# A change to a kernel

A Trainium2 kernel in raw Bass. Each change is traced through the code before it is run; then its result is given, and at the end why.

## The inputs

From the reference program:

~~~python
kernel_name = 'mk_decoder_preln_d2_seqx_r4_c74ec9'
~~~

The reference program's inputs, by name, type and shape:

~~~text
x: float32 [32, 112, 256]
ctx_768: float32 [32, 375, 192]
L0_attn_W_qk: float32 [256, 1024]
L0_attn_b_qk: float32 [1024]
L0_attn_W_v: float32 [256, 512]
L0_attn_b_v: float32 [512]
L0_attn_W_out: float32 [512, 256]
L0_attn_b_out: float32 [256]
L0_attn_ln_gamma: float32 [256]
L0_attn_ln_beta: float32 [256]
L0_xattn_Wq: float32 [256, 256]
L0_xattn_bq: float32 [256]
L0_xattn_Wk: float32 [256, 192]
L0_xattn_bk: float32 [256]
L0_xattn_Wv: float32 [256, 192]
L0_xattn_bv: float32 [256]
L0_xattn_Wo: float32 [256, 256]
L0_xattn_bo: float32 [256]
L0_ffn_gate_w: float32 [256, 8]
L0_ffn_gate_b: float32 [8]
L0_ffn_w1: float32 [8, 256, 1024]
L0_ffn_b1: float32 [8, 1024]
L0_ffn_w2: float32 [8, 1024, 256]
L0_ffn_b2: float32 [8, 256]
L1_attn_ln_g: float32 [256]
L1_attn_ln_b: float32 [256]
L1_attn_W_in: float32 [256, 1152]
L1_attn_b_in: float32 [1152]
L1_attn_W_out: float32 [512, 256]
L1_attn_b_out: float32 [256]
L1_attn_gamma_q: float32 [128]
L1_attn_beta_q: float32 [128]
L1_attn_gamma_k: float32 [128]
L1_attn_beta_k: float32 [128]
L1_xattn_norm_g: float32 [256]
L1_xattn_norm_b: float32 [256]
L1_xattn_tnorm_g: float32 [192]
L1_xattn_tnorm_b: float32 [192]
L1_xattn_Wq: float32 [256, 256]
L1_xattn_bq: float32 [256]
L1_xattn_Wk: float32 [192, 256]
L1_xattn_bk: float32 [256]
L1_xattn_Wv: float32 [192, 256]
L1_xattn_bv: float32 [256]
L1_ffn_router_w: float32 [8, 256]
L1_ffn_w1: float32 [8, 256, 512]
L1_ffn_w2: float32 [8, 512, 256]
~~~

## The kernel

This version passes the check below. Parts that the changes do not touch are left out, as marked.

~~~python
from contextlib import ExitStack
import numpy as np
import concourse.bass as bass
from concourse import mybir
ALU = mybir.AluOpType
ACT = mybir.ActivationFunctionType
F32 = mybir.dt.float32
AX_X = mybir.AxisListType.X
P = 128
EPS = 1e-5
GROUP = 4
ONE = 1
TWO = 2
LAST_STAGE = 7
def wide(ap, axis, n):
    shape = list(ap.shape)
    shape[axis] = n
    return ap.broadcast_to(shape)
class Parts:
    pass
class Chain:
    def __init__(self, eng, sem, before=0, length=None):
        self.eng, self.sem, self.before, self.length, self.n = eng, sem, before, length, 0
# ... lines 24 to 27 left out
    def close(self):
        assert self.length == self.n, (self.length, self.n)
def decoder(nc, d, out):
    B, T, D = d["x"].shape
    NG = B // GROUP
    GT = GROUP * T
    KD = D // P
    NKV = d["ctx_768"].shape[1]
    DC = d["ctx_768"].shape[2]
    KB = 125
    NJ = NKV // KB
    C1 = DC - P
    XH, XD = 16, D // 16
    XU = 4
    SU = XH // XU
    HALF = P // 2
    AH, AD = 8, 64
    E = 8
    SLOTS = 2 * P
    HALVES = (2 * B * T - E) // P + E
    PAIRED = HALVES // 2
    NT = PAIRED + E // 2
    ctx = ExitStack()
    with ctx:
        def sb(name, shape, dt=F32):
            return ctx.enter_context(nc.sbuf_tensor(name, shape, dt))
        stage_sems = []
        def sem(name):
            stage_sems.append(nc.alloc_semaphore(name=name))
            return stage_sems[-1]
        counts = []
        def count(name, start=ONE):
            counts.append((sem(name), start))
            return counts[-1][0]
# ... lines 62 to 70 left out
        psum = ctx.enter_context(nc.psum_tensor("banks", [P, 8, 512], F32))
        bank = [psum[:, i, :] for i in range(8)]
# ... lines 73 to 108 left out
        early = ctx.enter_context(ExitStack())
        def first_stage(name, shape):
            return early.enter_context(nc.sbuf_tensor(name, shape, F32))
# ... lines 112 to 121 left out
        XP = 4
        x_loaded = [sem(f"x_loaded{i}") for i in range(XP)]
# ... lines 124 to 184 left out
        with nc.Block() as block:
            @block.sync
            def _(sp):
                per = B // XP
                for i in range(XP):
                    sp.dma_start(x[:, i * per:(i + 1) * per, :],
                                 d["x"][i * per:(i + 1) * per].rearrange("b t d -> t b d")).then_inc(x_loaded[i], 16)
                for dst, src in setup_loads:
                    sp.dma_start(dst, src, allow_slow_non_contiguous=True).then_inc(loads, 16)
                for dst, src in later_loads:
                    sp.dma_start(dst, src, allow_slow_non_contiguous=True).then_inc(later, 16)
            @block.gpsimd
            def _(pool):
                made = Chain(pool, const_ready)
                made(pool.memset(ident[:], 0.0))
                made(pool.affine_select(out=ident[:], in_=ident[:], compare_op=ALU.not_equal, fill=1.0,
                                        base=0, pattern=[[-1, P]], channel_multiplier=1))
                for n in range(2):
                    wt = xa[n]
                    made(pool.memset(wt.wk[C1:P, 1, :], 0.0))
                    made(pool.memset(wt.wv[C1:P, 1, :], 0.0))
            @block.vector
            def _(dve):
                for b in range(B):
                    if b % (B // XP) == 0:
                        dve.wait_ge(x_loaded[b // (B // XP)], 16)
                    residual_stats(dve, b)
                dve.wait_ge(fold_ps, 1)
                dve.tensor_tensor(w.bo[:], w.bo[:], bank[0][0:T, 0:D], ALU.add)
                dve.tensor_tensor(xa[0].post[:], xa[0].post[:], bank[3][0:T, 0:D], ALU.add)
            @block.tensor
            def _(pe):
                pe.wait_ge(loads, 16 * len(setup_loads))
                for k in range(4):
                    pe.matmul(bank[0][0:T, 0:D], wide(w.bv[:, k:k + 1], 1, T), w.o[:, k, :],
                              start=(k == 0), stop=(k == 3))
                for k in range(KD):
                    last = pe.matmul(bank[3][0:T, 0:D], wide(xa[0].bv[:, k:k + 1], 1, T), xa[0].wo[:, k, :],
                                     start=(k == 0), stop=(k == KD - 1))
                last.then_inc(fold_ps, 1)
# ... lines 225 to 277 left out
        def rows_by_head(act, by_head, ps, rows_ready):
            for n in range(2):
                turned = ps[0:1, n * D:(n + 1) * D].rearrange("o (p h d) -> o h d p", h=2, d=XD)
# ... lines 281 to 309 left out
        def make_rstd_dve(dve, chain, std_ready, std_asked, stats, rs, tmp, double, six=None, width=D):
# ... lines 311 to 314 left out
            dve.sem_inc(std_asked, 1)
# ... lines 316 to 324 left out
        env = Parts()
        env.nc, env.d, env.B, env.T, env.D, env.NG, env.GT, env.KD = (
            nc, d, B, T, D, NG, GT, KD)
        env.NKV, env.DC, env.KB, env.NJ, env.C1, env.XH, env.XD, env.AH = (
            NKV, DC, KB, NJ, C1, XH, XD, AH)
        env.AD, env.E, env.bank, env.x, env.mv, env.rstd, env.ident, env.norm_tmp = (
            AD, E, bank, x, mv, rstd, ident, norm_tmp)
        env.stat6, env.scratch, env.w, env.xa, env.sem, env.count, env.start_counts = (
            stat6, scratch, w, xa, sem, count, start_counts)
        env.psum, env.XU, env.SU, env.HALF = psum, XU, SU, HALF
        env.residual_stats, env.make_rstd_dve, env.make_rstd_act = (
            residual_stats, make_rstd_dve, make_rstd_act)
# ... lines 337 to 351 stand in the diff
        for stage in stages[:LAST_STAGE]:
            stage(env)
# ... lines 354 to 365 stand in the diff
    UNITS = GROUP * 2
    HU = H // 2
    SCORE = (bank[0], bank[1])
    TURNED, PV, OT, Y = bank[2], bank[3], bank[6], bank[7]
# ... lines 370 to 375 left out
    with ExitStack() as st:
        def sb(name, shape):
            return st.enter_context(nc.sbuf_tensor(name, shape, F32))
# ... lines 379 to 383 left out
        xn = sb("sa_xn", [T, GROUP, D])
# ... lines 385 to 395 left out
        count, flag = e.count, sem
        std_asked, std_ready = flag("sa_std_asked"), flag("sa_std_ready")
        pre = flag("sa_pre")
        xn_ready = count("sa_xn_ready")
        xT_ps = count("sa_xT_ps")
        xT_ready = count("sa_xT_ready")
# ... lines 402 to 425 left out
        with nc.Block() as block:
            @block.sync
            def _(sp):
                for b in range(B):
                    sp.wait_ge(c_read, ONE + least(b - CROWS + 1))
                    rows_of = e.d["ctx_768"][b].rearrange("(j p) c -> p j c", p=e.KB)
                    for at in (slice(0, R16), slice(R16, e.KB)):
                        sp.dma_start(crows[at, b % CROWS], rows_of[at]).then_inc(c_loaded[b % CROWS], 16)
            @block.tensor
            def _(pe):
                def job(g, r, j, n):
                    to = JOB[n % 2]
                    if j == "xT":
                        pe.wait_ge(xn_ready, ONE + g * GROUP + GROUP)
# ... lines 440 to 444 left out
                    if j in ("q", "k"):
                        wt, done, ready, to = (w.q, q_ps, q_ready, JOB[0]) if j == "q" else \
                                              (w.k, k_ps, k_ready, JOB[1])
                        if n == 0:
                            pe.wait_ge(xT_ready, ONE + g * KD + KD)
# ... lines 450 to 667 left out
        HALF = 2.0 ** -0.5
# ... lines 669 to 674 left out
            def _(pool):
                e.fold_wide(pool, wide_ready)
            @block.tensor
            def _(pe):
                e.fold_pe(pe, wide_ready)
                e.bias_rows(pe, 0, bank[2], rows_ps)
                pe.wait_ge(rows_ready, 4)
                e.bias_cols(pe, rows, bank[3], cols_ps)
# ... lines 683 to 724 left out
def context_writer(e, layer, first, n, tag, sb):
    nc, sem, bank, ident, d = e.nc, e.sem, e.bank, e.ident, e.d
    H, HD, KB, NJ, NKV, DC, C1, VH = e.XH, e.XD, e.KB, e.NJ, e.NKV, e.DC, e.C1, e.VH
    D = e.D
# ... lines 729 to 737 left out
    halves = sb(tag + "halves", [P, 2, 2, 2, NKV + 1], F32R)
# ... lines 739 to 772 left out
    def sync(sp):
        sp.wait_ge(preset, PRESETS)
        for i in range(min(n, LOADS)):
            load(sp, i)
        done = LOADS
        for i in range(n):
            if layer == 1:
                while done < min(n, i + 2 + LOADS):
                    load(sp, done)
                    done += 1
            store(sp, i)
            if layer == 0 and i + LOADS < n:
                load(sp, i + LOADS)
    def stored(sp):
        for r in range(2):
            sp.wait_ge(k_stored[r], 16 * ((n + 1 - r) // 2))
            sp.wait_ge(v_stored[r], 16 * ((n + 1 - r) // 2))
# ... lines 790 to 797 left out
    def project(pe, i):
# ... lines 799 to 808 left out
        for js, to, done, ready in ((range(2), V01[i % 2], v01_ps, v01_ready),
                                    (range(2, NJ), V2[i % 2], v2_ps, v2_ready)):
            pe.wait_ge(ready, ONE + least(i - 1))
            for j in js:
                at = j % 2 * D
# ... lines 814 to 817 left out
    def tensor(pe, i):
        if layer == 1:
            if i == 0:
                turn(pe, 0)
            if i + 1 < n:
                turn(pe, i + 1)
        project(pe, i)
    def all_read(pe):
        pe.wait_ge(k_low, ONE + 2 * n)
        pe.wait_ge(v01_ready, ONE + n)
        pe.wait_ge(v2_ready, ONE + n)
# ... lines 829 to 852 left out
    def presets(dve):
        dve.memset(v[:], 0.0).then_inc(preset, 1)
        dve.wait_ge(preset, 1)
        dve.memset(v[:, :, :, :, HD:VH], 1.0).then_inc(preset, 1)
        for r in range(2):
            dve.tensor_scalar(halves[:, r, :, :, NKV], ident[:, 0:4].rearrange("p (m l) -> p m l", l=2),
                              0.0, None, ALU.mult).then_inc(preset, 1)
        if layer == 0:
            dve.memset(ctxT[C1:P, :, 1, :], 0.0).then_inc(preset, 1)
        else:
            dve.memset(cnat[:, :, :, DC:CW], 0.0).then_inc(preset, 1)
    def norm(dve, i):
        r = i % LOADS
        dve.wait_ge(ctx_loaded[r], 32 * (i // LOADS) + 32)
        for j in range(NJ):
            row = (first + i) * NJ + j
# ... lines 869 to 887 left out
    c.sync, c.stored, c.tensor, c.all_read = sync, stored, tensor, all_read
    c.scalar, c.presets, c.vector = scalar, presets, vector
    return c
def project_context(e):
    nc, sem, bank = e.nc, e.sem, e.bank
    B = e.B
    with ExitStack() as st:
        def sb(name, shape, dt=F32):
            return st.enter_context(nc.sbuf_tensor(name, shape, dt))
# ... lines 897 to 905 left out
            def _(sp):
                c.sync(sp)
                c.stored(sp)
            @block.tensor
            def _(pe):
                for i in range(B):
                    c.tensor(pe, i)
                    if i == HEADS:
                        pe.wait_ge(fold_chain, e.FOLDS)
                        e.bias_rows(pe, 1, bank[0], rows_ps)
                    if i == COLS:
                        pe.wait_ge(rows_ready, 4)
                        e.bias_cols(pe, rows, bank[1], cols_ps)
            @block.scalar
            def _(act):
                for i in range(B):
                    c.scalar(act, i)
                    if i == ASK:
                        e.make_rstd_act(act, c_std, c_asked, ctmp)
                    if i == HEADS:
                        act.wait_ge(fold_chain, e.FOLDS)
                        e.weights_by_head(act, 1)
                        act.wait_ge(rows_ps, 1)
                        e.rows_by_head(act, rows, bank[0], rows_ready)
                    if i == COLS:
                        act.wait_ge(cols_ps, 1)
                        e.bias_by_head(act, 1, bank[1])
            @block.vector
            def _(dve):
                c.presets(dve)
                for i in range(B):
                    c.vector(dve, i)
                    if i == ASK:
                        chain = Chain(dve, c_chain)
                        e.make_rstd_dve(dve, chain, c_std, c_asked, e.cmv, e.crstd[:], ctmp, False, e.cstat, e.DC)
                        e.fold_dve(dve, fold_chain)
def cross_attention(e, layer):
    nc, sem, psum, bank, x, mv, rstd, ident, d = e.nc, e.sem, e.psum, e.bank, e.x, e.mv, e.rstd, e.ident, e.d
    T, D, B, NG, KD, H, HD = e.T, e.D, e.B, e.NG, e.KD, e.XH, e.XD
    KB, NJ, NKV = e.KB, e.NJ, e.NKV
    HU, SU, HALF = e.XU, e.SU, e.HALF
# ... lines 947 to 951 left out
    SS = SU * NJ
    VW, VH = P // HU, e.VH
# ... lines 954 to 957 left out
    RING = 4
# ... lines 959 to 961 left out
    with ExitStack() as st:
        def sb(name, shape, dt=F32):
            return st.enter_context(nc.sbuf_tensor(n_ + name, shape, dt))
        def count(name):
            return e.count(n_ + name)
        def flag(name):
            return sem(n_ + name)
        xn = sb("xn", [T, D])
# ... lines 970 to 985 left out
        zeroed, made = flag("zeroed"), flag("made")
# ... lines 987 to 989 left out
        xn_ready, xT_ps, xT_ready = count("xn_ready"), count("xT_ps"), count("xT_ready")
# ... lines 991 to 1004 left out
        with nc.Block() as block:
            @block.sync
            def _(sp):
                def load_keys(g, s, half):
# ... lines 1009 to 1013 left out
                    for h in range(2):
                        for again in range(2):
                            at = h * HALF + again * 2 * HD
# ... lines 1017 to 1030 left out
                def load_query(g, s):
# ... lines 1032 to 1034 left out
                    for h in range(2):
                        for l in range(2):
                            for again in range(2):
                                at = h * HALF + (2 * l + again) * HD
# ... lines 1039 to 1060 left out
            def _(pe):
# ... lines 1062 to 1111 left out
                def values(g, u):
# ... lines 1113 to 1117 left out
                    for c in range(NJ):
                        for j in range(HU):
                            at = (c * H + q * HU + j) * VH
# ... lines 1121 to 1145 left out
                def group(g, is_first, last):
                    for i in range(NU * NJ):
                        u, c = divmod(i, NJ)
                        s, at = divmod(i, SS)
# ... lines 1150 to 1180 left out
            def _(act):
                e.make_rstd_act(act, std_ready, std_asked, e.norm_tmp)
                def copy_xT(g, s):
# ... lines 1184 to 1186 left out
                    act.activation(xnT[:].rearrange("p k t -> p (k t)"), JOB[:, 0:KD * T],
                                   ACT.Copy).then_inc(xT_ready, 1)
# ... lines 1189 to 1204 left out
                def group(g, is_first, last):
                    for i in range(NU * NJ):
                        u, c = divmod(i, NJ)
                        s, at = divmod(i, SS)
# ... lines 1209 to 1225 left out
            def _(pool):
                def make_diag(g, u):
                    pool.wait_ge(max_done, ONE + g * (2 * NU) + 2 * (u + 1))
                    pool.wait_ge(st_ps, ONE + since(g, NU * NJ, NJ * (u - RING + 1)))
                    pool.tensor_tensor(diag[:, u % RING], wide(ident[0:T, 0:T].unsqueeze(1), 1, HU),
                                      wide(mx[:, u % RING, :].unsqueeze(2), 2, T), ALU.mult).then_inc(diag_ready, 1)
                def add_post(g, s):
                    b = g * GROUP + s
                    pool.wait_ge(xn_ready, ONE + b + 1)
# ... lines 1235 to 1256 left out
            def _(dve):
                dve.memset(v[:, :, VROW:], 0.0).then_inc(made, 1)
                chain = Chain(dve, pre)
                e.make_rstd_dve(dve, chain, std_ready, std_asked, mv, rstd[:], e.norm_tmp, layer == 1, e.stat6)
                dve.tensor_scalar(ones[:], ident[0:T, 0:KB], 0.0, 1.0, ALU.mult, ALU.add).then_inc(made, 1)
                def norm_x(g, s):
                    b = g * GROUP + s
                    dve.wait_ge(xT_ps, ONE + b)
                    dve.tensor_scalar(xn[:], x[:, b, :], mv[:, b, 0:1], rstd[:, bass.ds(b, 1)],
                                      ALU.subtract, ALU.mult).then_inc(xn_ready, 1)
                def split_q(g, s):
# ... lines 1268 to 1270 left out
                    dve.tensor_tensor(q_all[:], JOB[:, 0:KD * T].rearrange("p (m t) -> p m t", t=T),
                                      wide(a.bq[:].unsqueeze(2), 2, T), ALU.add).then_inc(q_ready, 1)
# ... lines 1273 to 1305 left out
                def group(g, is_first, last):
                    for i in range(NU * NJ):
                        u, c = divmod(i, NJ)
                        s, at = divmod(i, SS)
# ... lines 1310 to 1333 left out
def experts(e, layer):
    nc, sem, bank, x, mv, rstd, ident, d = e.nc, e.sem, e.bank, e.x, e.mv, e.rstd, e.ident, e.d
    T, D, B, NG, GT, KD, E = e.T, e.D, e.B, e.NG, e.GT, e.KD, e.E
    n_ = f"f{layer}_"
    w1_d, w2_d = d[f"L{layer}_ffn_w1"], d[f"L{layer}_ffn_w2"]
    FF = w1_d.shape[2]
    NF = FF // P
    BIG = 3.0e38
    SLOTS = e.SLOTS
# ... lines 1343 to 1349 stand in the diff
        def count(name, start=ONE):
# ... lines 1351 to 1358 stand in the diff
        xn_ready, xT_ps, xT_ready = count("xn_ready"), count("xT_ps"), count("xT_ready")
# ... lines 1360 to 1369 stand in the diff
            logit = tmp("logit", [T, B, E])
            iota_i = tmp("iota_i", [T, NI], mybir.dt.int32)
            iota = tmp("iota", [T, NI])
            before = tmp("before", [T, T])
            ones = tmp("ones", [T, T])
            t0, one1, one2 = tmp("t0", [T, B, E]), tmp("one1", [T, B, E]), tmp("one2", [T, B, E])
            both = tmp("both", [T, B, E])
            num = tmp("num", [T, B, E])
            run = tmp("run", [T, 2, B, E])
            top = tmp("top", [T, 6, B])
            steps = tmp("steps", [T, E, STEPS])
            tiles = tmp("tiles", [T, 2, E])
            tend = tmp("tend", [T, 2, 2, E])
            jump = tmp("jump", [T, E])
# ... lines 1384 to 1390 stand in the diff
            with nc.Block() as block:
                @block.sync
                def _(sp):
                    gate = d["L0_ffn_gate_w"] if layer == 0 else d["router_T"]
                    with nc.allow_non_contiguous_dma(reason="eight columns of the gate"):
# ... lines 1396 to 1411 stand in the diff
                    made(pool.iota(iota_i[:], pattern=[[1, NI]], base=0, channel_multiplier=0))
                    made(pool.memset(ones[:], 1.0))
# ... lines 1414 to 1421 stand in the diff
                    def turn_in(g):
                        pe.wait_ge(xn_ready, ONE + g * GROUP + GROUP)
                        if g >= 2:
                            pe.wait_ge(xT_ready, ONE + (g - 1) * KD)
# ... lines 1426 to 1430 left out
                    def gate(g):
                        pe.wait_ge(xT_ready, ONE + (g + 1) * KD)
# ... lines 1433 to 1441 left out
                    for g in range(NG):
                        if g + 1 < NG:
                            turn_in(g + 1)
                        gate(g)
                    pe.wait_ge(chosen, 1)
                    pe.wait_ge(const_made, 4)
# ... lines 1448 to 1453 stand in the diff
                    for g in range(NG):
                        for k in range(KD):
                            act.wait_ge(xT_ps, ONE + g * KD + k + 1)
                            if g >= 2:
                                act.wait_ge(logit_ps, ONE + g - 1)
                            act.activation(xTg[:, g % 2, k, :], bank[g % 2 * KD + k][:, 0:GT], ACT.Copy)\
                               .then_inc(xT_ready, 1)
                    act.wait_ge(exp_asked, 1)
                    act.activation(top[:, 2, :], top[:, 2, :], ACT.Exp).then_inc(exp_done, 1)
                @block.vector
                def _(dve):
# ... lines 1465 to 1467 left out
                    def normed(g):
                        for s in range(GROUP):
                            b = g * GROUP + s
                            dve.tensor_scalar(xn[:, b, :], x[:, b, :], mv[:, b, 0:1], rstd[:, b:b + 1],
                                              ALU.subtract, ALU.mult).then_inc(xn_ready, 1)
# ... lines 1473 to 1481 left out
                    normed(0)
                    normed(1)
                    for g in range(NG):
                        if g + 2 < NG:
# ... lines 1486 to 1494 stand in the diff
                    def first_of_max(values, value, index, onehot):
                        link(dve.tensor_reduce(top[:, value, :], values, AX_X, ALU.max))
                        link(dve.tensor_tensor(t0[:], values, over_experts(value), ALU.is_equal))
                        link(dve.tensor_scalar(t0[:], t0[:], -float(E), float(E), ALU.mult, ALU.add))
                        link(dve.tensor_tensor(t0[:], t0[:], iw, ALU.add))
                        link(dve.tensor_reduce(top[:, index, :], t0[:], AX_X, ALU.min))
                        link(dve.tensor_tensor(onehot[:], iw, over_experts(index), ALU.is_equal))
# ... lines 1502 to 1506 left out
                    dve.sem_inc(chosen, 1)
                    link(dve.tensor_tensor(top[:, 2, :], top[:, 3, :], top[:, 0, :], ALU.subtract))
                    dve.sem_inc(exp_asked, 1)
# ... lines 1510 to 1516 left out
                    at, step = 0, 1
                    while step < B:
# ... lines 1519 to 1521 left out
                        at, step = 1 - at, 2 * step
# ... lines 1523 to 1556 left out
                    link(dve.tensor_tensor(num[:], run[:, at], num[:], ALU.subtract))
                    nf = num[:].rearrange("t b n -> t (b n)")
                    link(dve.tensor_tensor(nf, nf, bank[6][0:T, 0:B * E], ALU.add))
                    link(dve.tensor_tensor(far[:], num[:], wide(pairs.unsqueeze(1), 1, B), ALU.is_ge))
                    link(dve.tensor_tensor(far[:], far[:], wide(jump[:].unsqueeze(1), 1, B), ALU.mult))
                    link(dve.tensor_tensor(num[:], num[:], wide(single.unsqueeze(1), 1, B), ALU.add))
                    link(dve.tensor_tensor(num[:], num[:], far[:], ALU.add))
# ... lines 1564 to 1570 stand in the diff
        x_slots = tile_sb("x_slots", [P, 2, NS, D])
        xT = tile_sb("xT", [P, 2, KD, SLOTS])
        w1 = tile_sb("w1", [P, 2, KD, FF])
        w2 = tile_sb("w2", [P, 2, NF, D])
        b1 = tile_sb("b1", [P, 2, NF])
# ... lines 1576 to 1594 stand in the diff
                for r in range(2):
                    tile(i * 2 + r, i, r)
            for n in range((PAIRED - 1) // 2 * 2, NT):
# ... lines 1598 to 1625 stand in the diff
                    sp.wait_ge(y_ready, TWO + n - 1)
                    expert = sp.value_load(owner[0:1, bass.ds(n, 1)], min_val=0, max_val=E - 1)
                    one = bass.ds(expert, 1)
                    sp.dma_start(w1[:, r], w1_d[one].rearrange("o (k p) f -> p (o k) f", p=P))\
                      .then_inc(w_loaded[r], 16)
                    sp.dma_start(w2[:, r], w2_d[one].rearrange("o (k p) n -> p (o k) n", p=P))\
                      .then_inc(w_loaded[r], 16)
                    if layer == 0:
# ... lines 1634 to 1661 stand in the diff
                            at = (k * NS + j) * P
                            last = pe.transpose(bank[0][:, at:at + P], x_slots[:, r, j, k * P:(k + 1) * P],
                                                ident[:])
                    last.then_inc(turned, 1)
                def tile(n, i, r):
                    width = halves(n) * P
# ... lines 1668 to 1675 left out
                    if after(n, i, r):
                        turn(*after(n, i, r))
                    pe.wait_ge(y_ready, TWO + n - 1)
                    for j in range(halves(n)):
                        for f in range(NF):
                            if j == 0:
                                pe.wait_ge(h_raw if layer == 0 else h_ready, ONE + n * NF + f + 1)
# ... lines 1683 to 1692 stand in the diff
            def _(act):
                def copy_xT(n, i, r):
                    act.wait_ge(turned, TWO + n + 1)
                    width = halves(n) * P
                    act.activation(xT[:, r, :, 0:width],
                                   bank[0][:, 0:KD * SLOTS].rearrange("p (k s) -> p k s", s=SLOTS)[:, :, 0:width],
                                   ACT.Copy).then_inc(xT_copied, 1)
                def tile(n, i, r):
                    width = halves(n) * P
                    for f in range(NF):
                        act.wait_ge(up_ps, ONE + n * NF + f + 1)
                        act.wait_ge(down_ps, ONE + n)
                        if layer == 0:
                            act.activation(hT[:, f, 0:width], bank[1 + f % 3][:, 0:width], ACT.Gelu,
                                           bias=b1[:, r, f:f + 1]).then_inc(h_raw, 1)
                        else:
# ... lines 1709 to 1717 stand in the diff
            def _(dve):
                def tile(n, i, r):
                    width = halves(n) * P
                    if layer == 1:
                        for f in range(NF):
# ... lines 1723 to 1726 left out
                    dve.wait_ge(y_free, TWO + n - 1)
                    for j in range(halves(n)):
                        ps = bank[4 + 2 * r + j][:, 0:D]
                        if layer == 0:
                            last = dve.tensor_tensor(y[:, r, j, :], ps, b2[:, r, :], ALU.add)
# ... lines 1732 to 1750 stand in the diff
                @block.sync
                def _(sp):
                    late.sync(sp)
# ... lines 1754 to 1793 stand in the diff
    EE = 512
    NE = EE // P
    with ExitStack() as st:
        def sb(name, shape):
            return st.enter_context(nc.sbuf_tensor("ga_" + name, shape, F32))
        def count(name):
            return e.count("ga_" + name)
        def flag(name):
            return sem("ga_" + name)
        rstd1 = sb("rstd1", [T, B])
        xn = sb("xn", [T, GROUP, D])
# ... lines 1805 to 1813 left out
        xn_ready, xT_ps, xT_ready = count("xn_ready"), count("xT_ps"), count("xT_ready")
# ... lines 1815 to 1824 left out
        with nc.Block() as block:
            @block.tensor
            def _(pe):
                def turn_in(g):
                    pe.wait_ge(xn_ready, ONE + g * GROUP + GROUP)
# ... lines 1830 to 1840 left out
                def base(g):
                    pe.wait_ge(xT_ready, ONE + g * KD + KD)
# ... lines 1843 to 1855 left out
                def scores(g):
                    pe.wait_ge(qk_ready, ONE + g * 2 + 2)
                    for s in range(GROUP):
                        at = slice(s * T, (s + 1) * T)
                        last = pe.matmul(bank[3][0:T, at], kT[:, at], qT[:, at], start=True, stop=True)
                    last.then_inc(a_ps, 1)
                def attend(g):
                    pe.wait_ge(a_ready, ONE + g + 1)
                    pe.wait_ge(v_ready, ONE + g * GROUP + GROUP)
                    for m in range(NE):
                        if m >= 2:
                            pe.wait_ge(u_ready, ONE + g * NE + m + 1)
                        for s in range(GROUP):
                            at = slice(s * T, (s + 1) * T)
# ... lines 1870 to 1913 left out
            def _(act):
                e.make_rstd_act(act, std1, asked1, e.norm_tmp)
                e.make_rstd_act(act, std2, asked2, e.norm_tmp)
                def copy_xT(g):
                    for k in range(KD):
# ... lines 1919 to 1921 left out
                        act.activation(xnT[:, g % 2, k, :], bank[k][:, 0:GT], ACT.Copy).then_inc(xT_ready, 1)
                def silu_z(g):
                    act.wait_ge(z_ps, ONE + g + 1)
                    act.wait_ge(qk_ready, ONE + g * 2)
                    act.activation(zT[:], bank[2][:, 0:GT], ACT.Silu, bias=w.b_in_u[:, 8:9]).then_inc(z_ready, 1)
# ... lines 1927 to 1934 left out
                def relu(g):
                    act.wait_ge(a_ps, ONE + g + 1)
                    act.wait_ge(av_ps, ONE + g * NE)
                    act.activation(aT[:], bank[3][0:T, 0:GT], ACT.Relu, scale=1.0 / T).then_inc(a_relu, 1)
# ... lines 1939 to 1958 left out
            def _(pool):
                for g in range(NG):
                    pool.wait_ge(xn1_ready, ONE + g * GROUP + GROUP)
                    pool.tensor_tensor(xn1[:], xn1[:], wide(w.b_out[:].unsqueeze(1), 1, GROUP), ALU.add)\
                        .then_inc(xn1_based, 1)
# ... lines 1964 to 2055 left out
~~~

## The check

Each version is built for the chip and then run in the instruction-level simulator with its race detector on. The run must end, and the outputs must be finite and agree with the reference within bounds. A version can fail by a data race, a semaphore race, a deadlock, NaN or inf, wrong values, a read of memory that it has not written, or a refusal by the build. The simulator fills memory that was never written with NaN and refuses most reads of bytes that still belong to an earlier tile. The race detector takes semaphore waits and drains, with what follows from them, as order. Queue order serves between TensorE's matmuls and transposes, except in the row-tile case below; on another engine it does not order a compute instruction's write after an earlier compute instruction's read, whatever the distance. It also counts as data races, when nothing orders them, two engines on one PSUM bank and 32-partition quadrant, reads included; two matmuls from different row tiles of one tiling mode into one bank and quadrant; and two Pool instructions in which different Q7 cores both read or both write the same 16 partitions, the cores being counted from each operand's start partition. A wait on an engine's compute instruction covers its earlier compute instructions. Most reads of SBUF or PSUM bytes last written under another tensor's name are refused, padding included.

## Change 1, to the kernel above

~~~diff
--- before.py
+++ after.py
@@ -337,15 +337,16 @@
         env.k_halves = nc.dram_tensor("k_halves", [B, 2, 2, P, NKV + 1], F32, kind="Internal").ap()
         env.v_rows = nc.dram_tensor("v_rows", [B, P, NJ * XH * (XD + 1)], F32, kind="Internal").ap()
         env.q_halves = nc.dram_tensor("q_halves", [2, 2, 2, P, T], F32, kind="Internal").ap()
-        slot_x = nc.dram_tensor("slot_x", [(NT + PAIRED) * P, D], F32, kind="Internal").ap()
-        slot_y = nc.dram_tensor("slot_y", [(NT + PAIRED) * P, D], F32, kind="Internal").ap()
+        env.x_rows = nc.dram_tensor("x_rows", [ONE + B * T, D], F32, kind="Internal").ap()
+        env.y_rows = nc.dram_tensor("y_rows", [ONE + 2 * B * T, D], F32, kind="Internal").ap()
+        env.out = out
         env.cstat = cstat
         env.cmv, env.crstd, env.VH = cmv, crstd, XD + 1
         env.fold_wide, env.fold_pe, env.fold_dve, env.FOLDS = fold_wide, fold_pe, fold_dve, FOLDS
         env.bias_rows, env.rows_by_head, env.bias_cols = bias_rows, rows_by_head, bias_cols
         env.bias_by_head, env.weights_by_head = bias_by_head, weights_by_head
         env.later, env.later_n = later, 16 * len(later_loads)
-        env.slot_x, env.slot_y, env.SLOTS, env.NT, env.PAIRED = slot_x, slot_y, SLOTS, NT, PAIRED
+        env.SLOTS, env.NT, env.PAIRED = SLOTS, NT, PAIRED
         end_stage()
         stages = [self_attention, project_context, lambda e: cross_attention(e, 0), lambda e: experts(e, 0),
                   gated_attention, lambda e: cross_attention(e, 1), lambda e: experts(e, 1)]
@@ -354,12 +355,6 @@
             end_stage()
             if stage is self_attention:
                 early.close()
-        stored = sem("out_stored")
-        with nc.Block() as block:
-            @block.sync
-            def _(sp):
-                sp.dma_start(out.rearrange("b t d -> t b d"), x[:]).then_inc(stored, 16)
-                sp.wait_ge(stored, 16)
 def self_attention(e):
     nc, sem, bank, x, mv, rstd, ident, w = e.nc, e.sem, e.bank, e.x, e.mv, e.rstd, e.ident, e.w
     T, D, B, NG, GT, KD, H, HD = e.T, e.D, e.B, e.NG, e.GT, e.KD, e.AH, e.AD
@@ -1343,7 +1338,10 @@
     NS = SLOTS // P
     NT, PAIRED = e.NT, e.PAIRED
     STEPS = -(-B * T // SLOTS)
-    NI = max(NT, STEPS, E)
+    NQ = NS * PAIRED + NT - PAIRED
+    NI = max(NT, STEPS, E, P)
+    ROUND = 2.0 ** 23
+    PARTS = 4
     with ExitStack() as st:
         def sb(name, shape, dt=F32):
             return st.enter_context(nc.sbuf_tensor(n_ + name, shape, dt))
@@ -1351,8 +1349,8 @@
             return e.count(n_ + name, start)
         def flag(name):
             return sem(n_ + name)
-        xn = sb("xn", [T, B, D])
-        where = sb("where", [T, 2, B], mybir.dt.uint32)
+        came = sb("came", [P, NQ], mybir.dt.uint32)
+        goes = sb("goes", [P, NQ], mybir.dt.uint32)
         share = sb("share", [T, 2, B])
         owner = sb("owner", [1, NT], mybir.dt.int32)
         gate_loads, std_asked, std_ready, pre = flag("gate_loads"), flag("std_asked"), flag("std_ready"), flag("pre")
@@ -1360,10 +1358,11 @@
         logit_ps, logit_read = count("logit_ps"), count("logit_read")
         const_made, exp_asked, exp_done = flag("const_made"), flag("exp_asked"), flag("exp_done")
         top_chain, chosen, rank_ps = flag("top_chain"), flag("chosen"), flag("rank_ps")
-        cleared = flag("cleared")
+        rows_out, spread, slots_ps = flag("rows_out"), flag("spread"), flag("slots_ps")
         with ExitStack() as inner:
             def tmp(name, shape, dt=F32):
                 return inner.enter_context(nc.sbuf_tensor(n_ + name, shape, dt))
+            xn = tmp("xn", [T, B, D])
             xTg = tmp("xTg", [P, 2, KD, GT])
             gw = tmp("gate_w", [P, KD, E])
             gb = tmp("gate_b", [T, E])
@@ -1384,7 +1383,12 @@
             far = tmp("far", [T, B, E])
             own = tmp("own", [1, 2, NT, E])
             own1 = tmp("own1", [1, 3, NT])
-            zero = tmp("zero", [P, 7 * D]) if layer == 0 else None
+            zero = tmp("zero", [1, D])
+            row_i = tmp("row_i", [T, 2, B], mybir.dt.int32)
+            row = tmp("row", [T, 2 * B])
+            column, line = tmp("column", [T, 2 * B]), tmp("line", [T, 2 * B])
+            is_column, is_line = tmp("is_column", [T, 2 * B, NQ]), tmp("is_line", [T, 2 * B, P])
+            lower = tmp("lower", [P, NQ])
             with_bias = layer == 0
             gate_dmas = 2 if with_bias else 1
             e.start_counts()
@@ -1396,16 +1400,13 @@
                         sp.dma_start(gw[:], gate.rearrange("(k p) n -> p k n", p=P)).then_inc(gate_loads, 16)
                     if with_bias:
                         sp.dma_start(gb[:], d["L0_ffn_gate_b"].partition_broadcast(T)).then_inc(gate_loads, 16)
-                    if layer == 0:
-                        sp.wait_ge(const_made, 5)
-                        rows_ = e.slot_x.rearrange("(p r) c -> p (r c)", p=P)
-                        width = (NT + PAIRED) * D
-                        n = 0
-                        for at in range(0, width, 7 * D):
-                            w_ = min(7 * D, width - at)
-                            sp.dma_start(rows_[:, at:at + w_], zero[:, 0:w_]).then_inc(cleared, 16)
-                            n += 1
-                        sp.wait_ge(cleared, 16 * n)
+                    sp.wait_ge(const_made, 6)
+                    sp.dma_start(e.x_rows[0:ONE], zero[:]).then_inc(rows_out, 16)
+                    for g in range(NG):
+                        sp.wait_ge(xn_ready, ONE + g * GROUP + GROUP)
+                        sp.dma_start(e.x_rows[ONE + g * GT:ONE + (g + 1) * GT].rearrange("(s t) c -> t s c", t=T),
+                                     xn[:, g * GROUP:(g + 1) * GROUP, :]).then_inc(rows_out, 16)
+                    sp.wait_ge(rows_out, 16 * (NG + 1))
                 @block.gpsimd
                 def _(pool):
                     made = Chain(pool, const_made)
@@ -1414,8 +1415,8 @@
                     made(pool.memset(before[:], 1.0))
                     made(pool.affine_select(out=before[:], in_=before[:], compare_op=ALU.is_gt, fill=0.0,
                                             base=0, pattern=[[1, T]], channel_multiplier=-1))
-                    if layer == 0:
-                        made(pool.memset(zero[:], 0.0))
+                    made(pool.iota(row_i[:], pattern=[[B * T, 2], [T, B]], base=ONE, channel_multiplier=1))
+                    made(pool.memset(zero[:], 0.0))
                 @block.tensor
                 def _(pe):
                     pe.wait_ge(gate_loads, 16 * gate_dmas)
@@ -1448,6 +1449,13 @@
                     marks = both[:].rearrange("t b n -> t (b n)")
                     pe.matmul(bank[6][0:T, 0:B * E], before[:], marks, start=True, stop=True)
                     pe.matmul(bank[7][0:T, 0:B * E], ones[:], marks, start=True, stop=True).then_inc(rank_ps, 1)
+                    pe.wait_ge(xT_ready, ONE + NG * KD)
+                    for n in range(2 * B):
+                        if n % (2 * B // PARTS) == 0:
+                            pe.wait_ge(spread, n // (2 * B // PARTS) + 1)
+                        last = pe.matmul(bank[0][:, 0:NQ], is_line[:, n, :], is_column[:, n, :],
+                                         start=(n == 0), stop=(n == 2 * B - 1))
+                    last.then_inc(slots_ps, 1)
                 @block.scalar
                 def _(act):
                     e.make_rstd_act(act, std_ready, std_asked, e.norm_tmp)
@@ -1486,9 +1494,10 @@
                             normed(g + 2)
                         read_logits(g)
                     dve.wait_ge(logit_read, ONE + NG)
-                    dve.wait_ge(const_made, 4)
+                    dve.wait_ge(const_made, 5)
                     link = Chain(dve, top_chain)
                     link(dve.tensor_copy(iota[:], iota_i[:]))
+                    link(dve.tensor_copy(row[:], row_i[:].rearrange("t c b -> t (c b)")))
                     iw = wide(iota[:, 0:E].unsqueeze(1), 1, B)
                     def over_experts(row):
                         return wide(top[:, row, :].unsqueeze(2), 2, E)
@@ -1564,7 +1573,28 @@
                     for c, onehot in enumerate((one1, one2)):
                         link(dve.tensor_tensor(t0[:], num[:], onehot[:], ALU.mult))
                         link(dve.tensor_reduce(top[:, c, :], t0[:], AX_X, ALU.add))
-                        link(dve.tensor_copy(where[:, c, :], top[:, c, :]))
+                    slot = top[:, 0:2, :].rearrange("t c b -> t (c b)")
+                    link(dve.tensor_scalar(column[:], slot, 1.0 / P, 0.5 / P - 0.5, ALU.mult, ALU.add))
+                    link(dve.tensor_scalar(column[:], column[:], ROUND, None, ALU.add))
+                    link(dve.tensor_scalar(column[:], column[:], -ROUND, None, ALU.add))
+                    link(dve.scalar_tensor_tensor(out=line[:], in0=column[:], scalar=-float(P), in1=slot,
+                                                  op0=ALU.mult, op1=ALU.add))
+                    per = 2 * B // PARTS
+                    for n in range(PARTS):
+                        at = slice(n * per, (n + 1) * per)
+                        link(dve.tensor_tensor(is_line[:, at], wide(iota[:, 0:P].unsqueeze(1), 1, per),
+                                               wide(line[:, at].unsqueeze(2), 2, P), ALU.is_equal))
+                        link(dve.tensor_tensor(is_column[:, at], wide(iota[:, 0:NQ].unsqueeze(1), 1, per),
+                                               wide(column[:, at].unsqueeze(2), 2, NQ), ALU.is_equal))
+                        link(dve.tensor_tensor(is_column[:, at], is_column[:, at],
+                                               wide(row[:, at].unsqueeze(2), 2, NQ), ALU.mult))
+                        dve.sem_inc(spread, 1)
+                    dve.wait_ge(slots_ps, 1)
+                    link(dve.tensor_copy(goes[:], bank[0][:, 0:NQ]))
+                    link(dve.tensor_scalar(lower[:], bank[0][:, 0:NQ], B * T + 0.5, -float(B * T), ALU.is_gt,
+                                           ALU.mult))
+                    link(dve.tensor_tensor(lower[:], lower[:], bank[0][:, 0:NQ], ALU.add))
+                    link(dve.tensor_copy(came[:], lower[:]))
         tiles_done = st.enter_context(ExitStack())
         def tile_sb(name, shape, dt=F32):
             return tiles_done.enter_context(nc.sbuf_tensor(n_ + name, shape, dt))
@@ -1576,19 +1606,14 @@
         b2 = tile_sb("b2", [P, 2, D])
         hT = tile_sb("hT", [P, NF, SLOTS])
         y = tile_sb("y", [P, 2, NS, D])
-        SENT = 8
-        scattered = [flag(f"scattered{i}") for i in range(SENT)]
         w_loaded = [flag("w_even"), flag("w_odd")]
         x_loaded = [flag("x_even"), flag("x_odd")]
-        y_stored, y_free = flag("y_stored"), count("y_free", TWO)
+        y_stored, y_free = [flag("y_even_stored"), flag("y_odd_stored")], count("y_free", TWO)
         turned, y_ready = count("turned", TWO), count("y_ready", TWO)
         xT_copied = count("xT_copied")
         up_ps, h_raw, h_ready = count("up_ps"), count("h_raw"), count("h_ready")
         down_ps = count("down_ps")
         W_DMAS = 4 if layer == 0 else 2
-        NOW = 14
-        if layer == 0:
-            early = context_writer(e, 1, 0, NOW, "c_", tile_sb)
         e.start_counts()
         def all_tiles(eng, tile):
             with eng.Fori(0, (PAIRED - 1) // 2) as i:
@@ -1598,28 +1623,40 @@
                 tile(n, n // 2, n % 2)
         def halves(n):
             return 1 if type(n) is int and n >= PAIRED else NS
-        def first_row(n):
-            return n * SLOTS if halves(n) == NS else PAIRED * SLOTS + (n - PAIRED) * P
+        def slots_of(n, j):
+            return NS * n + j if halves(n) == NS else NS * PAIRED + n - PAIRED
+        def loaded(n, i, r):
+            return i * (16 * NS) + 16 * NS if halves(n) == NS else sum(16 * halves(m) for m in range(r, n + 1, 2))
         def after(n, i, r):
             return None if type(n) is int and n + 1 == NT else (n + 1, i + r, 1 - r)
         with nc.Block() as block:
             @block.gpsimd
             def _(pool):
-                for i in range(2 * B):
-                    b, c = divmod(i, 2)
-                    if i >= SENT:
-                        pool.wait_ge(scattered[i % SENT], 16 * (i // SENT))
-                    pool.indirect_dma_start(
-                        out=e.slot_x, out_offset=bass.IndirectOffsetOnAxis(ap=where[:, c, b:b + 1], axis=0),
-                        in_=xn[:, b, :], in_offset=None).then_inc(scattered[i % SENT], 16)
-                def tile(n, i, r):
+                def gather(n):
+                    pool.wait_ge(turned, TWO + max(n - 1, 0))
+                    for j in range(halves(n)):
+                        at = slots_of(n, j)
+                        pool.indirect_dma_start(
+                            out=x_slots[:, n % 2, j, :], out_offset=None, in_=e.x_rows,
+                            in_offset=bass.IndirectOffsetOnAxis(ap=came[:, at:at + 1], axis=0))\
+                            .then_inc(x_loaded[n % 2], 16)
+                def scatter(n):
                     pool.wait_ge(y_ready, TWO + n + 1)
-                    js = halves(n)
-                    pool.dma_start(e.slot_y[bass.ds(first_row(n), js * P), :].rearrange("(j p) c -> p j c", p=P),
-                                   y[:, r, 0:js]).then_inc(y_stored, 16)
-                    pool.wait_ge(y_stored, n * 16 + 16)
-                    pool.sem_inc(y_free, 1)
-                all_tiles(pool, tile)
+                    for j in range(halves(n)):
+                        at = slots_of(n, j)
+                        pool.indirect_dma_start(
+                            out=e.y_rows, out_offset=bass.IndirectOffsetOnAxis(ap=goes[:, at:at + 1], axis=0),
+                            in_=y[:, n % 2, j, :], in_offset=None).then_inc(y_stored[n % 2], 16)
+                gather(0)
+                gather(1)
+                for n in range(NT):
+                    if n + 2 < NT:
+                        gather(n + 2)
+                    scatter(n)
+                    if n >= 1:
+                        pool.wait_ge(y_stored[(n - 1) % 2], sum(16 * halves(m) for m in range((n - 1) % 2, n, 2)))
+                        pool.sem_inc(y_free, 1)
+                pool.wait_ge(y_stored[(NT - 1) % 2], sum(16 * halves(m) for m in range((NT - 1) % 2, NT, 2)))
             @block.sync
             def _(sp):
                 def weights(n, i, r):
@@ -1634,28 +1671,15 @@
                         sp.dma_start(b1[:, r], d["L0_b1_cols"][one].rearrange("o p f -> p (o f)"))\
                           .then_inc(w_loaded[r], 16)
                         sp.dma_start(b2[:, r], wide(d["L0_ffn_b2"][one], 0, P)).then_inc(w_loaded[r], 16)
-                def rows_in(n, i, r):
-                    sp.wait_ge(turned, TWO + n - 1)
-                    js = halves(n)
-                    sp.dma_start(x_slots[:, r, 0:js], e.slot_x[bass.ds(first_row(n), js * P), :].rearrange(
-                        "(j p) c -> p j c", p=P)).then_inc(x_loaded[r], 16)
                 def tile(n, i, r):
                     if after(n, i, r):
-                        rows_in(*after(n, i, r))
                         weights(*after(n, i, r))
                 weights(0, 0, 0)
-                if layer == 0:
-                    early.sync(sp)
-                for r in range(SENT):
-                    sp.wait_ge(scattered[r], 16 * (2 * B // SENT))
-                rows_in(0, 0, 0)
                 all_tiles(sp, tile)
-                if layer == 0:
-                    early.stored(sp)
             @block.tensor
             def _(pe):
                 def turn(n, i, r):
-                    pe.wait_ge(x_loaded[r], i * 16 + 16)
+                    pe.wait_ge(x_loaded[r], loaded(n, i, r))
                     pe.wait_ge(xT_copied, ONE + n)
                     for k in range(KD):
                         for j in range(halves(n)):
@@ -1683,10 +1707,6 @@
                             last = pe.matmul(bank[4 + 2 * r + j][:, 0:D], hT[:, f, j * P:(j + 1) * P],
                                              w2[:, r, f, :], start=(f == 0), stop=(f == NF - 1))
                     last.then_inc(down_ps, 1)
-                if layer == 0:
-                    for m in range(NOW):
-                        early.tensor(pe, m)
-                    early.all_read(pe)
                 turn(0, 0, 0)
                 all_tiles(pe, tile)
             @block.scalar
@@ -1709,9 +1729,6 @@
                             act.activation(hT[:, f, 0:width], bank[1 + f % 3][:, 0:width], ACT.Relu).then_inc(h_raw, 1)
                     if after(n, i, r):
                         copy_xT(*after(n, i, r))
-                if layer == 0:
-                    for m in range(NOW):
-                        early.scalar(act, m)
                 copy_xT(0, 0, 0)
                 all_tiles(act, tile)
             @block.vector
@@ -1732,19 +1749,14 @@
                         else:
                             last = dve.tensor_copy(y[:, r, j, :], ps)
                     last.then_inc(y_ready, 1)
-                if layer == 0:
-                    early.presets(dve)
-                    for m in range(NOW):
-                        early.vector(dve, m)
                 all_tiles(dve, tile)
-        RING = 8
+        RING = 3
+        tiles_done.close()
+        near = sb("near", [T, RING, 2, GROUP, D])
+        collected = [flag(f"collected{i}") for i in range(RING)]
+        added, out_stored = flag("added"), flag("out_stored")
         if layer == 0:
-            tiles_done.close()
-        near = sb("near", [T, RING, 2, D])
-        collected = [flag(f"collected{i}") for i in range(RING)]
-        added = flag("added")
-        if layer == 0:
-            late = context_writer(e, 1, NOW, B - NOW, "d_", sb)
+            late = context_writer(e, 1, 0, B, "d_", sb)
             e.start_counts()
         with nc.Block() as block:
             if layer == 0:
@@ -1754,40 +1766,45 @@
                     late.stored(sp)
                 @block.tensor
                 def _(pe):
-                    for m in range(B - NOW):
+                    for m in range(B):
                         late.tensor(pe, m)
                 @block.scalar
                 def _(act):
-                    for m in range(B - NOW):
+                    for m in range(B):
                         late.scalar(act, m)
+            else:
+                @block.sync
+                def _(sp):
+                    for g in range(NG):
+                        sp.wait_ge(added, 2 * GROUP * (g + 1))
+                        sp.dma_start(e.out[g * GROUP:(g + 1) * GROUP].rearrange("b t d -> t b d"),
+                                     x[:, g * GROUP:(g + 1) * GROUP, :]).then_inc(out_stored, 16)
+                    sp.wait_ge(out_stored, 16 * NG)
             @block.gpsimd
             def _(pool):
-                for b in range(B):
-                    if b >= RING:
-                        pool.wait_ge(added, 2 * (b - RING + 1))
+                for g in range(NG):
+                    if g >= RING:
+                        pool.wait_ge(added, 2 * GROUP * (g - RING + 1))
                     for c in range(2):
-                        pool.indirect_dma_start(
-                            out=near[:, b % RING, c, :], out_offset=None, in_=e.slot_y,
-                            in_offset=bass.IndirectOffsetOnAxis(ap=where[:, c, b:b + 1], axis=0))\
-                            .then_inc(collected[b % RING], 16)
+                        first = ONE + c * (B * T) + g * GT
+                        pool.dma_start(near[:, g % RING, c], e.y_rows[first:first + GT].rearrange(
+                            "(s t) d -> t s d", t=T)).then_inc(collected[g % RING], 16)
             @block.vector
             def _(dve):
                 link = Chain(dve, added)
                 if layer == 0:
                     late.presets(dve)
                 for b in range(B):
-                    dve.wait_ge(collected[b % RING], 32 * (b // RING + 1))
+                    if layer == 0:
+                        late.vector(dve, b)
+                    g, s = divmod(b, GROUP)
+                    dve.wait_ge(collected[g % RING], 32 * (g // RING + 1))
                     for c in range(2):
-                        link(dve.scalar_tensor_tensor(out=x[:, b, :], in0=near[:, b % RING, c, :],
+                        link(dve.scalar_tensor_tensor(out=x[:, b, :], in0=near[:, g % RING, c, s, :],
                                                       scalar=share[:, c, b:b + 1], in1=x[:, b, :], op0=ALU.mult,
                                                       op1=ALU.add))
                     if layer == 0:
                         e.residual_stats(dve, b)
-                        if b % 2 == 1:
-                            late.vector(dve, b // 2)
-                if layer == 0:
-                    for m in range(B // 2, B - NOW):
-                        late.vector(dve, m)
 def gated_attention(e):
     nc, sem, bank, x, mv, rstd, ident, w = e.nc, e.sem, e.bank, e.x, e.mv, e.rstd, e.ident, e.w
     T, D, B, NG, GT, KD = e.T, e.D, e.B, e.NG, e.GT, e.KD
~~~

### Trace

1. Hunks in order.
- `decoder`: `slot_x`, `slot_y` become `x_rows` (1+B·T rows) and `y_rows` (1+2·B·T rows); `env.out` added; final output block removed.
- `experts` constants: `NQ`, `NI`, `ROUND = 2.0 ** 23`, `PARTS = 4`; `where` becomes `came`, `goes`; `xn` moves to `inner`; flags `rows_out`, `spread`, `slots_ps`.
- `inner` temporaries: `zero` [1, D], `row_i`, `row`, `column`, `line`, `is_column`, `is_line`, `lower`.
- sync: clearing of `slot_x` replaced by stores of `zero` and `xn` to `x_rows`.
- pool: one more iota, `zero` memset in both layers.
- PE: 2·B matmuls into bank 0.
- DVE: slot split into column and line, one-hot masks, then `goes` and `came`.
- tile phase: gathers and scatters on Pool, counts `x_loaded`, `y_stored[2]`; early context writer removed.
- final phase: `near` [T, 3, 2, GROUP, D], plain loads, the whole context writer, output DMA for layer 1.

2. Sizes. `bank[0][:, 0:KD * SLOTS]` with SLOTS 256 must fit 512 columns, which KD = 2 and D = 256 do. `range(B // 2, B - NOW)` and the even split of (NT+PAIRED) into chunks of 7 fit B = 32, T = 64: HALVES = 4088//128 + 8 = 39, PAIRED = 19, NT = 23, NT+PAIRED = 42 = NQ. These values are inferred, but the findings below hardly depend on them.

3. Space: is `inner` too large? `is_line` is 64·128·4 = 32768 bytes, `is_column` 64·42·4 = 10752, `xn` 32768. The tile phase loses `xn` and the early writer; `near` is 24576 bytes. The full total cannot be formed from the printed lines, and the growth falls where the old tile buffers (about 54 KiB plus the writer) were absent. No refusal is visible.

4. Constants. Pool makes `iota_i`, `ones`, `before` twice, `row_i`, `zero`: six. DVE waits for 5, which covers `row_i`; sync waits for 6 before reading `zero`. Closed. `row_i` holds 1 + c·2048 + b·64 + t, which matches `x_rows[ONE + g * GT ...]` viewed as "(s t) c" for c = 0.

5. Stores to `x_rows`: for g = 0 sync waits ONE+4, for g = 7 ONE+32, then `rows_out` for 16·9. Every normalized row is stored before the block ends, and `rows_out` has only its full value waited for. Closed.

6. Bank 0 reuse: PE waits `xT_ready` ≥ ONE + NG·KD, after ACT has read the last `xTg` bank, then `spread` ≥ 1..4 at n = 0, 16, 32, 48. DVE reads bank 0 after `slots_ps`. One group, `start` at n = 0 only. Lhs is [64, 128], rhs [64, 42], out [128, 42]: legal. Closed.

7. Slot split. Does it give floor(slot/128) for every slot? The first line gives v = (slot + 0.5)/128 − 0.5, the next adds 8388608, the third subtracts it.
- slot 128: v = 0.5039; the sum rounds to 8388609, column 1. Right.
- slot 127: v = 0.4961; column 0. Right.
- slot 64: v = 0.0039; column 0. Right.
- slot 0: v = −0.49609375; the sum is 8388607.50390625. That lies below 2^23, where fp32 spacing is 0.5, not 1. It rounds to 8388607.5, and the subtraction leaves −0.5.
The Trainium skill's VectorE page gives fp32 internal compute, and each step is also stored to an F32 tile, so nothing restores the integer.

8. Extent of that error. Column becomes −0.5 where v < −0.25, that is (slot + 0.5) < 32: slots 0 to 31. For slots 32 to 63, v is above −0.25 and the sum rounds to 8388608, column 0. The damage is exactly 32 slots.

9. Does the mask heal it? `line = -128 * column + slot` gives slot + 64, so the `is_line` row matches some line 64..95. `is_column` compares iota 0..41 with −0.5: no match, an all-zero row. The product adds nothing to bank 0. Column 0, lines 0..31 therefore stay 0 in `goes` and `came`.

10. Are slots 0..31 occupied? `before` keeps 1 where i > p, an exclusive rank, and `run` minus `num` is exclusive as well, so ranks start at 0. Tile 0 covers slots 0..255, starting at the old `first_row(0)` = 0. With 4096 assignments over 8 experts, some expert has a full pair and fills the first tile. The lines that place `pairs` and `single` are left out, but the slot layout starts at 0.

11. Consequence. Tile 0 gathers row 0 (zeros) in partitions 0..31 and scatters those results to `y_rows[0]`. The 32 rows of `y_rows` belonging to the true assignments are named by no entry of `goes`. No other line writes `y_rows`; nothing clears it. In layer 0 it is fresh internal DRAM, which the simulator fills with NaN. The final phase loads every row but row 0 with `e.y_rows[first:first + GT]`, and `scalar_tensor_tensor` multiplies by `share` and adds into `x`.

12. Pool ring. gather(2) waits TWO+1, tile 0 turned. `loaded`: n = 0 gives 32; n = 18 gives i = 9, 320; n = 19 and later use sums with 16 per single. n = 22: ten pairs (0..18) 320, plus 16 for 20 and 22: 352. Scatter(n) follows the wait for n−2's stores made in trip n−1, so `y_stored[r]` never mixes two tiles. `y_free` reaches TWO+n−1 after n−1 tiles: no cycle. Closed.

13. Row 0 of `y_rows`. Padding slots all have `goes` = 0, and scatters of tile n and n+1 are in flight together, likewise j = 0 and j = 1. The Trainium skill says DMAs on one queue are not ordered, so these are unordered writes of one row. Row 0 is never read. Whether the detector resolves the rows of an indirect destination is not shown; the prior code had eight indirect scatters into one tensor in flight, at disjoint rows. This stays a possible race report.

14. Final phase. `near` slot g % 3 is refilled after `added` ≥ 8·(g−2); `collected` is waited at 32 per pass. Output DMA in layer 1 waits 8·(g+1) and then 16·NG. All closed.

15. Weighing. The rounding below 2^23 is arithmetic and happens on every schedule; it leaves rows of `y_rows` unwritten in layer 0, and they are loaded and added to `x`. The unordered writes of row 0 rank second, uncertain in how they are reported. Since unwritten DRAM comes as NaN, the forecast is NaN in `x`, with an unwritten-read report as the near alternative.

Verdict before the run: it produces NaN or inf (chance of passing: 9 in 100).

### Result

The version failed with a data race.

~~~text
RaceCondition: Single-core race (core 0)
WRITE(y_rows) without proper synchronization with prior op WRITE(y_rows) that updates f0_y_even_stored to 16, but this WRITE only waited on f0_y_even_stored >= 0 since its last clear or decrement (99 increments before that are not counted). Both are SDMA packets (numbered per (queue, engine) ring, over the whole run, in the order their producers registered them): prior is packets on SWDGE queue 0 (qPoolDynamic) engines 0,1,2,3,4,5,6,7 (#6 on engine 0); current is packets on SWDGE queue 0 (qPoolDynamic) engines 8,9,10,11,12,13,14,15 (#11 on engine 0): the two DMAs spray these bytes over their e [cut]
Prior Instruction I-9802 :  PL DMACopy out=[dt.float32@y_rows_set:[[256, 7169], [1, 256]]] in=[dt.float32@f0_y_set:[[1024, 128], [1, 256]], dt.uint32@f0_goes_set:[[66, 128], [1, 1]], R[Pool_last_index_9800]] queue=qPoolDynamic mode=Copy oob_is_err=True cce_op=AluOpType.bypass single_packet=False ant_dge_precooked=False  update:S[f0_y_even_stored]+=16
Current Instruction I-9819 :  PL DMACopy out=[dt.float32@y_rows_set:[[256, 7169], [1, 256]]] in=[dt.float32@f0_y_set+768:[[1024, 128], [1, 256]], dt.uint32@f0_goes_set+3:[[66, 128], [1, 1]], R[Pool_last_index_9817]] queue=qPoolDynamic mode=Copy oob_is_err=True cce_op=AluOpType.bypass single_packet=False ant_dge_precooked=False  update:S[f0_y_odd_stored]+=16
~~~

## Trying a fix

Step 13 foresaw the overlap: goes column 0 (tile 0) and column 3 (tile 1) both name row 0, unordered. Prior engines 0-7 match partitions 0-31, which steps 7 to 9 zeroed. Padding needs rows of its own, and ROUND a base with unit spacing below it.

~~~diff
--- before.py
+++ after.py
@@ -339,5 +339,5 @@
         env.q_halves = nc.dram_tensor("q_halves", [2, 2, 2, P, T], F32, kind="Internal").ap()
         env.x_rows = nc.dram_tensor("x_rows", [ONE + B * T, D], F32, kind="Internal").ap()
-        env.y_rows = nc.dram_tensor("y_rows", [ONE + 2 * B * T, D], F32, kind="Internal").ap()
+        env.y_rows = nc.dram_tensor("y_rows", [ONE + 2 * B * T + (NT + PAIRED) * P, D], F32, kind="Internal").ap()
         env.out = out
         env.cstat = cstat
@@ -1341,5 +1341,5 @@
     NQ = NS * PAIRED + NT - PAIRED
     NI = max(NT, STEPS, E, P)
-    ROUND = 2.0 ** 23
+    ROUND = 1.5 * 2.0 ** 23
     PARTS = 4
     with ExitStack() as st:
@@ -1390,4 +1390,6 @@
             is_column, is_line = tmp("is_column", [T, 2 * B, NQ]), tmp("is_line", [T, 2 * B, P])
             lower = tmp("lower", [P, NQ])
+            spare_i = tmp("spare_i", [P, NQ], mybir.dt.int32)
+            spare = tmp("spare", [P, NQ])
             with_bias = layer == 0
             gate_dmas = 2 if with_bias else 1
@@ -1401,5 +1403,5 @@
                     if with_bias:
                         sp.dma_start(gb[:], d["L0_ffn_gate_b"].partition_broadcast(T)).then_inc(gate_loads, 16)
-                    sp.wait_ge(const_made, 6)
+                    sp.wait_ge(const_made, 7)
                     sp.dma_start(e.x_rows[0:ONE], zero[:]).then_inc(rows_out, 16)
                     for g in range(NG):
@@ -1417,4 +1419,5 @@
                                             base=0, pattern=[[1, T]], channel_multiplier=-1))
                     made(pool.iota(row_i[:], pattern=[[B * T, 2], [T, B]], base=ONE, channel_multiplier=1))
+                    made(pool.iota(spare_i[:], pattern=[[P, NQ]], base=ONE + 2 * B * T, channel_multiplier=1))
                     made(pool.memset(zero[:], 0.0))
                 @block.tensor
@@ -1495,8 +1498,9 @@
                         read_logits(g)
                     dve.wait_ge(logit_read, ONE + NG)
-                    dve.wait_ge(const_made, 5)
+                    dve.wait_ge(const_made, 6)
                     link = Chain(dve, top_chain)
                     link(dve.tensor_copy(iota[:], iota_i[:]))
                     link(dve.tensor_copy(row[:], row_i[:].rearrange("t c b -> t (c b)")))
+                    link(dve.tensor_copy(spare[:], spare_i[:]))
                     iw = wide(iota[:, 0:E].unsqueeze(1), 1, B)
                     def over_experts(row):
@@ -1591,5 +1595,8 @@
                         dve.sem_inc(spread, 1)
                     dve.wait_ge(slots_ps, 1)
-                    link(dve.tensor_copy(goes[:], bank[0][:, 0:NQ]))
+                    link(dve.tensor_scalar(lower[:], bank[0][:, 0:NQ], 0.0, None, ALU.is_equal))
+                    link(dve.tensor_tensor(lower[:], lower[:], spare[:], ALU.mult))
+                    link(dve.tensor_tensor(lower[:], lower[:], bank[0][:, 0:NQ], ALU.add))
+                    link(dve.tensor_copy(goes[:], lower[:]))
                     link(dve.tensor_scalar(lower[:], bank[0][:, 0:NQ], B * T + 0.5, -float(B * T), ALU.is_gt,
                                            ALU.mult))
~~~

Each empty slot now goes to its own row from 7169 up, below 15617, so no two scatters share a row. Slots 0 to 31 round to column 0 and their assignments are written. The Pool chain makes seven constants and the waits follow. The two added tiles cost 528 bytes per partition. The main risk is a fault in the final phase that the race hid, or a space total resting on left-out lines. Chance of passing: 77 in 100.

The patched version passed the check.

The run confirms the patch as a whole, in the simulator; it was not run on a chip. For the check it cures the fault: empty slots get distinct rows and no wait is added between the scatters. It gives up no overlap between the scatters, and adds 8448 more rows of `y_rows`, two small tiles, one Pool instruction and four VectorE instructions. No run tested the `ROUND` hunk alone. That the shared row is row 0 follows from the code, since the message prints no row.

## Why change 1 failed

The Trainium skill's DMA page decides the case: two DMAs on one queue are not ordered, and the destination indices of one scatter must be unique. Before the change, `where` named only assigned slots, each a row of its own, and the stores of `y` were plain DMAs, each waited for before the next.

Row 0 is never read (`first = ONE + ...`), so the reported race alone would not harm a chip. The rounding fault is a second fault, but it can supply one side of the reported pair: if slots 0 to 31 are assigned, which rests on left-out lines, only that fault makes them name row 0. It then also leaves their 32 rows of `y_rows` unwritten (no run shows it). Engines 0 to 7 serve partitions 0 to 63 of a 128-partition transfer, so the message fits partitions 0 to 31 but does not single them out.

On a chip. Only the checker objects to the shared row 0 taken alone; by the code and the pages no harm to the result on a chip follows from it (not run), but the rounding fault, if slots 0 to 31 are assigned, leaves their 32 rows of `y_rows` unwritten there too, and they are loaded and added to `x`.

The trace in hindsight. Step 13 found the shared row 0 and the unordered scatters, then left them as "a possible race report", in doubt whether the detector resolves the rows of an indirect destination. The old scatters that it compared went through `where` only to distinct assigned slots; the new ones scatter whole tiles, padding included.

Step 15 ranked the NaN first, although the scatters of tiles 0 and 1 precede every load of `y_rows`. The rounding arithmetic of steps 7 to 9 recounts correctly, and the patched version repairs it.

Step 2 had D right but guessed the other sizes, and B = 32 with T = 64 cannot both hold. The message prints 7169 rows and 66 columns, so B·T is 3584, PAIRED 31 and NT 35. The "2048" of step 4, the "4096 assignments" of step 10, the `is_column` size of step 3, the 42 columns of step 6, the "iota 0..41" of step 9 (0..65 in fact) and the last counts of step 12 fall with them. The 24576 bytes of `near` stand, since D is 256. The figures that rest on B = 32 or T = 64 alone are not confirmed by the message: `is_line` and `xn` in step 3, the "b·64" of step 4, the counts of step 5, the wait points and the 64 of step 6. The last tile is n = 34, whose `loaded` is 16 pairs at 32 plus two singles at 16, or 544.

To carry over. When a scatter of assigned rows becomes a scatter of whole padded tiles, check where the empty slots point: a shared dump row is an overlapping write within and between DMAs that no queue orders, even if nothing reads it.
